# A change to a kernel

A Trainium2 kernel in raw Bass. Each change is traced through the code before it is run; then its result is given, and at the end why.

## The inputs

The reference program's inputs, by name, type and shape:

~~~text
L0_attn_hidden_states: float32 [4, 1024, 256]
L0_attn_ln_weight: float32 [256]
L0_attn_in_proj_w: float32 [1216, 256]
L0_attn_conv_w: float32 [640, 4]
L0_attn_conv_b: float32 [640]
L0_attn_dt_bias: float32 [64]
L0_attn_A_log: float32 [64]
L0_attn_D: float32 [64]
L0_attn_norm_weight: float32 [512]
L0_attn_out_proj_w: float32 [256, 512]
L0_ffn_gate_w: float32 [64, 256]
L0_ffn_experts_w1: float32 [64, 176, 256]
L0_ffn_experts_w2: float32 [64, 256, 176]
L0_ffn_shared_gate_up: float32 [704, 256]
L0_ffn_shared_down: float32 [256, 352]
~~~

## The kernel

This version passes the check below. Parts that the changes do not touch are left out, as marked.

~~~python
import numpy as np
import concourse.bass as bass
from concourse import mybir
from contextlib import ExitStack, contextmanager
F32 = mybir.dt.float32
ALU = mybir.AluOpType
ACT = mybir.ActivationFunctionType
B, T, H = 4, 1024, 256
CI, NS, NH, P = 512, 64, 64, 8
TAPS, CH = 4, 32
EPS = 1e-5
TILE = 128
NT = B * T // TILE
HALF = TILE // 2
PAIRS = B // 2
KH = H // 128
XB = CI // 128
NB = XB + 1
CT = TILE // CH
HQ = 4
HG = NH // HQ
GT = 4
NG = NT // GT
NE, EI, TOPK = 64, 176, 6
EK = EI // 2
SI = 2 * EI
SB = -(-SI // 128)
REGION = B * T + 128
BLANK = REGION // 32
# ... lines 30 to 33 left out
LEAD = 4
def done(n, back=0):
    return n + 1 + LEAD - back
def wait_alone(eng, sem, value, passed):
    eng.wait_ge(sem, value)
    eng.sem_inc(passed, 1)
@contextmanager
def loop_semaphores(nc, names):
    with ExitStack() as ctx:
        sems = {name: ctx.enter_context(nc.semaphore(name)) for name in names.split()}
        with nc.Block() as block:
            @block.vector
            def _(dve):
                for s in sems.values():
                    dve.sem_inc(s, LEAD)
        yield sems
        with nc.Block() as block:
            @block.vector
# ... lines 52 to 309 stand in the diff
             "s0 s1 decayed0 state0 decayed1 state1 "
             "y_scaled y_both y_gated y_sq out_done ms_eps rms xl attn x_loaded0 x_loaded1 pool_passed")
    with loop_semaphores(nc, names) as s, ExitStack() as ctx:
        def sb(name, shape):
# ... lines 314 to 326 stand in the diff
        v = sb("v", [128, 2, CT, HG, CH])
        m = v
# ... lines 329 to 340 stand in the diff
        pa, pb, pc, pd, pg, ph = (bank(f"bank_{k}") for k in ("xbc", "bc", "out", "x", "diag", "off"))
        ring = [bank("ring0"), bank("ring1")]
        parts = (range(0, 2), range(2, NB))
# ... lines 344 to 381 stand in the diff
                return [res["tokT"][:, bass.ds(n, 1), k, :].rearrange("p a b -> p (a b)") for k in range(KH)]
            def project_xbc(n, part):
                xt = tokens(n)
                pe.wait_ge(s[("gate", "cb_masked")[part]], done(n, 1))
                for b in parts[part]:
                    for k in range(KH):
                        last = nc.tensor.matmul(projected[b], c["w_xbc"][:, k, b * 128:(b + 1) * 128], xt[k],
                                                start=(k == 0), stop=(k == KH - 1))
                last.then_inc(s[("proj_x0", "proj_xbc")[part]], 1)
            def project_gate(n):
                xt = tokens(n)
                pe.wait_ge(s["tap0"], done(n))
                for b in range(XB):
                    for k in range(KH):
                        last = nc.tensor.matmul(pa[:, b * 128:(b + 1) * 128], c["w_gate"][:, k, b * 128:(b + 1) * 128],
                                                xt[k], start=(k == 0), stop=(k == KH - 1))
                last.then_inc(s["proj_gate"], 1)
            def turn(n, q):
                xbc = cv[:, q].rearrange("p a b c -> p a (b c)")
                pe.wait_ge(s["xbc"], done(n))
                nc.tensor.transpose(pb[:, 0:128], xbc[:, XB, :], c["ident"][:]).then_inc(s["turned_bc"], 1)
                pe.wait_ge(s["e_exp"], done(n, 1))
                for b in range(XB):
                    last = nc.tensor.transpose(pd[:, b * 128:(b + 1) * 128], xbc[:, b, :], c["ident"][:])
                last.then_inc(s["turned_x"], 1)
# ... lines 407 to 413 left out
            def decay_sums(n, q, chunks):
                pe.wait_ge(s["masked_dA"], done(n))
                for ch in chunks:
                    if ch >= 2:
                        pe.wait_ge(s[f"m{ch - 2}"], done(n))
                    else:
                        pe.wait_ge(s[f"state{ch}"], done(n, 1))
                    nc.tensor.matmul(ring[ch % 2][:], c["later"][:], v[:, q, ch].rearrange("p a b -> p (a b)"),
                                     start=True, stop=True).then_inc(s[f"d{ch}"], 1)
# ... lines 423 to 429 left out
            def within_chunks(n, q, chunks):
# ... lines 431 to 437 left out
                for ch in chunks:
                    pe.wait_ge(s[f"m{ch}"], done(n))
# ... lines 440 to 446 left out
            def states(n, q, j):
# ... lines 448 to 456 left out
                for b in range(2):
                    ch, rows = 2 * b + j, slice(CH * (2 * b + j), CH * (2 * b + j) + CH)
# ... lines 459 to 465 left out
                    last = nc.tensor.matmul(pc[:, 0:H], y[:, q, b * 128:(b + 1) * 128], c["w_out"][:, b, :],
                                            start=(b == 0), stop=(b == XB - 1))
                pe.wait_ge(s["y_sq"], done(n))
                for b in range(XB):
                    last = nc.tensor.matmul(pc[:, H:H + 1], ysq[:, q, b * 128:(b + 1) * 128], c["ones"][:, 0:1],
                                            start=(b == 0), stop=(b == XB - 1))
# ... lines 472 to 506 left out
        def _(act):
            def newest_tap(n, q):
                act.wait_ge(s["taps_halo"], done(n, 2))
                act.wait_ge(s["xbc"], done(n, 1))
                for blocks, ready, sem in zip(parts, ("proj_x0", "proj_xbc"), ("tap0", "tap1")):
                    act.wait_ge(s[ready], done(n))
                    for b in blocks:
                        src = projected[b].rearrange("p (a t) -> p a t", a=2)
                        nc.scalar.activation(xw[:, q, b, :, TAPS - 1:], src, ACT.Copy)
                        last = nc.scalar.activation(acc[:, b], src, ACT.Identity,
                                                    bias=c["conv_b"][:, b:b + 1], scale=c["conv_w"][:, b, TAPS - 1:TAPS])
# ... lines 518 to 594 left out
            def rms(n, q):
                pool.wait_ge(s["ms_eps"], done(n))
                nc.gpsimd.tensor_tensor(small[:, q, 1:2], small[:, q, 0:1], c["minus_half"][:, 0:1], ALU.pow)\
                    .then_inc(s["rms"], 1)
# ... lines 599 to 693 left out
            def mean_square(n, q):
                dve.wait_ge(s["out_done"], done(n))
                nc.vector.tensor_scalar(small[:, q, 0:1], pc[:, H:H + 1], 1.0 / CI, EPS, ALU.mult, ALU.add)\
                    .then_inc(s["ms_eps"], 1)
# ... lines 698 to 700 left out
                nc.vector.scalar_tensor_tensor(res["attn"][:, bass.ds(n, 1), :].rearrange("p a b -> p (a b)"),
                                               pc[:, 0:H], small[:, q, 1:2], xl[:, q], ALU.mult, ALU.add)\
# ... lines 703 to 742 left out
def route(nc, once, c, tok, x_tiles, xm_rows, places):
# ... lines 744 to 747 left out
    with loop_semaphores(nc, names) as s, ExitStack() as ctx:
        def sb(name, shape, dt=F32):
            return ctx.enter_context(nc.sbuf_tensor(name, shape, dt))
        xin = sb("p3_x", [128, 2, GT, H])
# ... lines 752 to 754 left out
        st = sb("p3_st", [128, 2, 2, GT, 6])
        mv = sb("p3_mv", [128, 2, 2, GT, 2])
        small = sb("p3_small", [128, 2, 12, GT])
# ... lines 758 to 763 left out
        runs = tok["run"]
# ... lines 765 to 770 left out
        banks = [ctx.enter_context(nc.psum_tensor(f"p3_bank{k}", [128, 512], F32)) for k in range(8)]
        turn, rt, gbank, ubank, cnt = banks[0:2], banks[2], banks[3:5], banks[5:7], banks[7]
        blocks = [(b, min(128, SI - 128 * b)) for b in range(SB)]
        cleared = once("route_cleared")
        with nc.Block() as block:
            @block.vector
            def _(dve):
                nc.vector.memset(runs[:], 0.0).then_inc(cleared, 1)
                dve.wait_ge(cleared, 1)
        block = ctx.enter_context(nc.Block())
# ... lines 781 to 810 left out
            def nbias(n, q, w, a_rstd, a_nbias):
                dve.wait_ge(s[a_rstd], done(n))
                nc.vector.scalar_tensor_tensor(small[:, q, 3 * w + 2], mv[:, q, w, :, 0], -1.0, small[:, q, 3 * w + 1],
                                               ALU.mult, ALU.mult).then_inc(s[a_nbias], 1)
# ... lines 815 to 933 left out
            def rstd(n, q, w, var, rstd):
                pool.wait_ge(s[var], done(n))
                nc.gpsimd.tensor_tensor(small[:, q, 3 * w + 1], small[:, q, 3 * w], c["minus_half"][:, 0:GT], ALU.pow)\
                    .then_inc(s[rstd], 1)
# ... lines 938 to 1053 left out
                nc.tensor.matmul(cnt[:, 0:GT * NE], c["before"][:], sel[:, q].rearrange("p a b -> p (a b)"),
                                 start=True, stop=False)
# ... lines 1056 to 1081 left out
        def sb(name, shape, dt=F32):
            return ctx.enter_context(nc.sbuf_tensor(name, shape, dt))
# ... lines 1084 to 1090 left out
        one = sb("p4_one", [128, NE])
# ... lines 1092 to 1095 left out
        ps = ctx.enter_context(nc.psum_tensor("p4_ps", [128, NE], F32))
# ... lines 1097 to 1100 left out
        block = ctx.enter_context(nc.Block())
        @block.tensor
        def _(pe):
            nc.tensor.matmul(ps[:], c["all"][:], tok["run"][:], start=True, stop=True).then_inc(counted, 1)
            for j in range(J):
                pe.wait_ge(listed_loaded[j], 16)
                nc.tensor.transpose(ps_rows[:, 128 * j:128 * j + 128], listed[:, j], c["ident"][:]).then_inc(rows_turned, 1)
# ... lines 1108 to 1157 left out
            then(nc.vector.tensor_copy(tok["rows"][:, 0:MAXT].rearrange("p (t j) -> p j t", j=J),
                                       ps_rows[:].rearrange("p (j t) -> p j t", j=J)))
        @block.gpsimd
        def _(pool):
            scatter_group(nc, tok, 1, range(GT))
            pool.wait_ge(tok["scattered"][1], 16 * GT * TOPK * (NG // 2))
            for j in range(J):
                pool.wait_ge(pages_ready, j + 1)
                pool.indirect_dma_start(listed[:, j], None, places.rearrange("(a b) o -> a (b o)", b=128),
                                        bass.IndirectOffsetOnAxis(ap=page[:, j:j + 1], axis=0)).then_inc(listed_loaded[j], 16)
        @block.scalar
        def _(act):
            act.wait_ge(experts_ready, J)
            act.dma_start(tab_dram.rearrange("(p j) -> p j", p=128), expert[:]).then_inc(experts_stored, 16)
            act.wait_ge(experts_stored, 16)
            act.dma_start(tok["tile"][:, 0:MAXT], tab_dram[None, :]).then_inc(experts_loaded, 16)
            act.wait_ge(experts_loaded, 16)
def experts(nc, once, c, tok, dram, xm_rows, y_rows):
    WIDE = 4
    x_loaded = [once(f"expert_x_loaded{q}") for q in range(WIDE)]
# ... lines 1178 to 1180 left out
    with loop_semaphores(nc, names) as s, ExitStack() as ctx:
        def sb(name, shape, dt=F32):
            return ctx.enter_context(nc.sbuf_tensor(name, shape, dt))
# ... lines 1184 to 1195 left out
        block = ctx.enter_context(nc.Block())
# ... lines 1197 to 1236 left out
            def turn(n, q, it):
                pe.wait_ge(x_loaded[q], 16 * it + 16)
                for k in range(KH):
                    last = nc.tensor.transpose(ps_x[q % 2][:, k * TILE:(k + 1) * TILE], xe[:, q, k * 128:(k + 1) * 128],
                                               c["ident"][:])
                last.then_inc(s["turned"], 1)
# ... lines 1243 to 1283 left out
                nc.vector.tensor_copy(idx[:, q], tok["rows"][:, bass.ds(n, 1)]).then_inc(s["rows"], 1)
            def keep_xT(n, q):
                dve.wait_ge(s["turned"], done(n))
                dve.wait_ge(s["h"], done(n, 2))
                nc.vector.tensor_copy(xT[:, q % 2], ps_x[q % 2][:, 0:KH * TILE]).then_inc(s["xT"], 1)
# ... lines 1289 to 1310 left out
        def _(act):
# ... lines 1312 to 1335 left out
def combine(nc, once, c, tok, y_rows, out):
# ... lines 1337 to 1341 left out
    with loop_semaphores(nc, names) as s, ExitStack() as ctx:
        def sb(name, shape, dt=F32):
            return ctx.enter_context(nc.sbuf_tensor(name, shape, dt))
# ... lines 1345 to 1351 left out
        res = sb("p6_res", [128, WIDE, H])
        st = sb("p6_st", [128, WIDE, 6])
        mv = sb("p6_mv", [128, WIDE, 2])
        small = sb("p6_small", [128, WIDE, 4])
        block = ctx.enter_context(nc.Block())
# ... lines 1357 to 1359 left out
        def _(pool):
# ... lines 1361 to 1366 left out
            def rstd(n, q):
                pool.wait_ge(s["var"], done(n))
                nc.gpsimd.tensor_tensor(small[:, q, 1:2], small[:, q, 0:1], c["minus_half"][:, 0:1], ALU.pow)\
                    .then_inc(s["rstd"], 1)
# ... lines 1371 to 1384 left out
        def _(dve):
            def slots(n, q):
# ... lines 1387 to 1390 left out
                for k in range(TOPK):
                    last = nc.vector.scalar_tensor_tensor(junk[:, q, k], c["expert"][:], choice[:, q, k:k + 1],
                                                          tok["shift"][:], ALU.is_equal, ALU.mult,
                                                          accum_out=shift[:, q, k:k + 1])
# ... lines 1395 to 1397 left out
            def sums(n, q, it):
# ... lines 1399 to 1407 left out
                nc.vector.bn_stats(st[:, q], acc[:, q]).then_inc(s["stats"], 1)
                wait_alone(dve, s["stats"], done(n), s["dve_passed"])
                nc.vector.bn_aggr(mv[:, q], st[:, q]).then_inc(s["mean_var"], 1)
                dve.wait_ge(s["mean_var"], done(n))
                nc.vector.tensor_scalar(small[:, q, 0:1], mv[:, q, 1:2], EPS, None, ALU.add).then_inc(s["var"], 1)
            def nbias(n, q):
                dve.wait_ge(s["rstd"], done(n))
                nc.vector.scalar_tensor_tensor(small[:, q, 2:3], mv[:, q, 0:1], -1.0, small[:, q, 1:2],
                                               ALU.mult, ALU.mult).then_inc(s["nbias"], 1)
            def result(n, q, it):
                dve.wait_ge(s["norm"], done(n))
                dve.wait_ge(s[f"stored{q}"], 16 * it + LEAD)
                nc.vector.tensor_tensor(res[:, q], acc[:, q], tile_of(tok["x2"], n), ALU.add).then_inc(s["result"], 1)
# ... lines 1421 to 1443 left out
        def _(act):
            with act.Fori(0, NT // WIDE) as it:
                for q in range(WIDE):
                    n = WIDE * it + q
                    act.wait_ge(s["nbias"], done(n))
                    nc.scalar.activation(acc[:, q], acc[:, q], ACT.Identity, bias=small[:, q, 2:3], scale=small[:, q, 1:2])\
                        .then_inc(s["norm"], 1)
        @block.sync
        def _(sp):
            with sp.Fori(0, NT // WIDE) as it:
                for q in range(WIDE):
                    n = WIDE * it + q
                    sp.wait_ge(s["result"], done(n))
                    sp.dma_start(tile_of(out, n), res[:, q]).then_inc(s[f"stored{q}"], 16)
            for q in range(WIDE):
                sp.wait_ge(s[f"stored{q}"], 16 * (NT // WIDE) + LEAD)
def build(nc, src, dram, out):
    xm_rows = nc.dram_tensor("xm_rows", (B * T + 128, H), F32, kind="Internal").ap()
    places = nc.dram_tensor("places", (NE * REGION, 1), F32, kind="Internal").ap()
    y_rows = nc.dram_tensor("y_rows", (MAXT * 128 + 128, H), F32, kind="Internal").ap()
    tab_dram = nc.dram_tensor("tile_table", (MAXT,), mybir.dt.int32, kind="Internal").ap()
    with ExitStack() as ctx:
        def sb(name, shape, dt=F32):
# ... lines 1467 to 1485 stand in the diff
               "zero": zero,
               "left": sb("left", [1, 1], mybir.dt.int32),
               "xm": attn, "x2": sb("x2", [128, NT, H]), "shared": sb("shared", [128, NT, H]),
               "weight": sb("weight", [128, NT, TOPK]), "slot": sb("slot", [128, NT, TOPK]),
               "choice": sb("choice", [128, NT, TOPK]), "shift": sb("shift", [128, NE]), "rows": sb("rows", [128, MAXT + 8]),
               "run": sb("run", [128, NE]), "tile": sb("tile", [1, MAXT + 4], mybir.dt.int32),
               "freed": sb("freed", [1, NE], mybir.dt.int32), "rounds": sb("rounds", [1, 1], mybir.dt.int32)}
        route(nc, once, c, tok, dram["x"], xm_rows, places)
        tables(nc, once, c, tok, places, tab_dram)
        experts(nc, once, c, tok, dram, xm_rows, y_rows)
        combine(nc, once, c, tok, y_rows, out)
def constants():
    p, l = np.arange(128)[:, None], np.arange(128)[None, :]
    same = (p // CH) == (l // CH)
# ... lines 1500 to 1514 left out
def kernel(L0_attn_hidden_states, L0_attn_ln_weight, L0_attn_in_proj_w, L0_attn_conv_w, L0_attn_conv_b, L0_attn_dt_bias,
# ... lines 1516 to 1521 left out
    def rows(a):
# ... lines 1523 to 1527 left out
    tiles = x.reshape(PAIRS, 2, NT // PAIRS, HALF, H).transpose(1, 3, 2, 0, 4).reshape(128, NT, H)
# ... lines 1529 to 1554 left out
    src = {n: nc.dram_tensor("in_" + n, a.shape, F32, kind="ExternalInput").ap() for n, a in arrays.items()}
    dram = {n: nc.dram_tensor("in_" + n, a.shape, F32, kind="ExternalInput").ap() for n, a in big.items()}
# ... lines 1557 to 1561 left out
~~~

## The check

Each version is built for the chip and then run in the instruction-level simulator with its race detector on. The run must end, and the outputs must be finite and agree with the reference within bounds. A version can fail by a data race, a semaphore race, a deadlock, NaN or inf, wrong values, a read of memory that it has not written, or a refusal by the build. The simulator fills memory that was never written with NaN and refuses most reads of bytes that still belong to an earlier tile.

## Change 1, to the kernel above

~~~diff
--- before.py
+++ after.py
@@ -52,258 +52,279 @@
             def _(dve):
                 for s in sems.values():
                     dve.sem_clear(s)
-def load_constants(nc, sb, once, src):
-    early = ("minus_half", "ident", "ln_w", "w_dt", "dt_bias", "a_log", "later", "whole0", "whole1")
-    c = {name: sb("c_" + name, list(ap.shape), F32) for name, ap in src.items()}
-    loaded, a_exp, late_loaded = once("constants_loaded"), once("a_exp"), once("late_constants_loaded")
-    with nc.Block() as block:
+def prepare(nc, once, c, src, res, kept, x_tiles, places, xm_rows):
+    early = ("ident", "minus_half", "ln_w", "w_dt", "dt_bias", "a_log", "later", "whole0", "whole1")
+    late = ("w_xbc", "w_gate", "conv_b", "conv_w", "until32", "until32q", "until", "ones", "w_out", "norm_w", "skip")
+    later = [name for name in src if name not in early + late]
+    X = 3
+    QT = 8
+    NQ = NT // QT
+    W = QT * NH
+    names = ("early_loaded late_loaded later_loaded cleared blanked w_dt_scaled a_exp weights_scaled "
+             "stats mean_var var scale eps_var rstd nbias kept_stats normed turned kept_xT dt_done dt_kept "
+             "absolute small_exp one_more log correction correction2 softplus dA sums0 sums1 sums2 exps0 exps1 exps2 states_dt halved "
+             "permuted permuted_kept")
+    with ExitStack() as ctx:
+        def sb(name, shape):
+            return ctx.enter_context(nc.sbuf_tensor(name, shape, F32))
+        s = {name: once("p1_" + name) for name in names.split()}
+        x_loaded = [once(f"p1_x_loaded{q}") for q in range(X)]
+        xin = sb("p1_x", [128, X, GT, H])
+        xl = sb("p1_xl", [128, 2, GT, H])
+        st = sb("p1_st", [128, 2, GT, 6])
+        mv = sb("p1_mv", [128, 2, GT, 2])
+        small = sb("p1_small", [128, 2, 4, GT])
+        e = sb("p2_e", [128, NQ, W])
+        u = sb("p2_u", [128, NQ, W])
+        lg = sb("p2_l", [128, NQ, W])
+        ps_turn = [[ctx.enter_context(nc.psum_tensor(f"p1_turn{q}{k}", [128, GT * TILE], F32)) for k in range(KH)]
+                   for q in range(2)]
+        ps_dt = ctx.enter_context(nc.psum_tensor("p1_dt", [128, 2, GT, NH], F32))
+        ps = [ctx.enter_context(nc.psum_tensor(f"p2_sum{k}", [128, W], F32)) for k in range(2)]
+        ps_perm = ctx.enter_context(nc.psum_tensor("p2_perm", [128, CT, QT * HG], F32))
+        block = ctx.enter_context(nc.Block())
+        def piece(name, n):
+            return res[name][:, n * QT:(n + 1) * QT, :].rearrange("p a b -> p (a b)")
+        def group(a, g):
+            return a[:, g * GT:(g + 1) * GT]
         @block.sync
         def _(sp):
-            for name in early:
-                sp.dma_start(c[name][:], src[name]).then_inc(loaded, 16)
-            sp.wait_ge(loaded, 16 * len(early))
-        @block.scalar
-        def _(act):
-            act.wait_ge(loaded, 16 * len(early))
-            nc.scalar.activation(c["a_log"][:], c["a_log"][:], ACT.Exp).then_inc(a_exp, 1)
-            act.wait_ge(a_exp, 1)
-    return c, {name: ap for name, ap in src.items() if name not in early}, late_loaded
-def norm_in(nc, c, res, x_tiles, late, late_loaded):
-    names = ("x_loaded0 x_loaded1 stats mean_var var_eps rstd nbias ln sum_sq ms_eps rms xn turned "
-             "scaled kept dt_done dt_kept kept_stats dve_passed pool_passed")
-    with loop_semaphores(nc, names) as s, ExitStack() as ctx:
-        def sb(name, shape):
-            return ctx.enter_context(nc.sbuf_tensor(name, shape, F32))
-        xin = sb("p1_x", [128, 2, GT, H])
-        xl = sb("p1_xl", [128, 2, GT, H])
-        sq = sb("p1_sq", [128, 2, GT, H])
-        st = sb("p1_st", [128, 2, GT, 6])
-        mv = sb("p1_mv", [128, 2, GT, 2])
-        small = sb("p1_small", [128, 2, 6, GT])
-        xs = sb("p1_xs", [128, 2, KH, GT * TILE])
-        ps_turn = [[ctx.enter_context(nc.psum_tensor(f"p1_turn{q}{k}", [128, GT * TILE], F32)) for k in range(KH)]
-                   for q in range(2)]
-        ps_dt = [ctx.enter_context(nc.psum_tensor(f"p1_dt{q}", [128, GT, NH], F32)) for q in range(2)]
-        block = ctx.enter_context(nc.Block())
-        @block.sync
-        def _(sp):
-            with sp.Fori(0, NG // 2) as it:
-                for q in range(2):
-                    n = 2 * it + q
-                    sp.wait_ge(s["ln"], done(n, 2))
-                    sp.dma_start(xin[:, q], x_tiles[:, bass.ds(n * GT, GT), :]).then_inc(s[f"x_loaded{q}"], 16)
-            for name, ap in late.items():
-                sp.dma_start(c[name][:], ap).then_inc(late_loaded, 16)
+            def load(g):
+                if g >= X:
+                    sp.wait_ge(s["normed"], g - X + 1)
+                sp.dma_start(xin[:, g % X], group(x_tiles, g)).then_inc(x_loaded[g % X], 16)
+            for g in range(X):
+                load(g)
+            for name in late:
+                sp.dma_start(c[name][:], src[name]).then_inc(s["late_loaded"], 16)
+            for g in range(X, NG):
+                load(g)
+            for name in later:
+                sp.dma_start(c[name][:], src[name]).then_inc(s["later_loaded"], 16)
+            parts_of_places = places.rearrange("(a p r) o -> a p (r o)", p=128, r=BLANK)
+            sp.wait_ge(s["cleared"], 1)
+            for part in parts_of_places:
+                sp.dma_start(part, kept["blank"][:]).then_inc(s["blanked"], 16)
+            sp.dma_start(xm_rows[B * T:B * T + 128, :], kept["zero"][:]).then_inc(s["blanked"], 16)
+            sp.wait_ge(s["late_loaded"], 16 * len(late))
+            sp.wait_ge(s["later_loaded"], 16 * len(later))
+            sp.wait_ge(s["blanked"], 16 * (NE * REGION // (128 * BLANK) + 1))
         @block.vector
         def _(dve):
-            def variance(n, q, it):
-                dve.wait_ge(s[f"x_loaded{q}"], 16 * it + 16 + LEAD)
+            def moments(g):
+                q = g % 2
+                dve.wait_ge(x_loaded[g % X], 16 * (g // X + 1))
+                if g >= 2:
+                    dve.wait_ge(s["normed"], g - 1)
                 for t in range(GT):
-                    last = nc.vector.bn_stats(st[:, q, t, :], xin[:, q, t, :])
+                    last = nc.vector.bn_stats(st[:, q, t, :], xin[:, g % X, t, :])
                 last.then_inc(s["stats"], 1)
-                wait_alone(dve, s["stats"], done(n), s["dve_passed"])
+                dve.wait_ge(s["stats"], g + 1)
                 for t in range(GT):
                     last = nc.vector.bn_aggr(mv[:, q, t, :], st[:, q, t, :])
                 last.then_inc(s["mean_var"], 1)
-                dve.wait_ge(s["mean_var"], done(n))
-                nc.vector.tensor_scalar(small[:, q, 0], mv[:, q, :, 1], EPS, None, ALU.add).then_inc(s["var_eps"], 1)
-            def nbias(n, q):
-                dve.wait_ge(s["rstd"], done(n))
+                dve.wait_ge(s["mean_var"], g + 1)
+                nc.vector.tensor_scalar(small[:, q, 0], mv[:, q, :, 1], 1.0 + EPS, EPS * EPS, ALU.mult, ALU.add)\
+                    .then_inc(s["var"], 1)
+                nc.vector.tensor_scalar(small[:, q, 1], mv[:, q, :, 1], EPS, None, ALU.add).then_inc(s["eps_var"], 1)
+            def biases(g):
+                q = g % 2
+                dve.wait_ge(s["scale"], g + 1)
                 nc.vector.scalar_tensor_tensor(small[:, q, 3], mv[:, q, :, 0], -1.0, small[:, q, 2],
                                                ALU.mult, ALU.mult).then_inc(s["nbias"], 1)
-                dve.wait_ge(s["nbias"], done(n))
-                nc.vector.tensor_copy(res["rstd"][:, bass.ds(n * GT, GT)], small[:, q, 2])
-                nc.vector.tensor_copy(res["nbias"][:, bass.ds(n * GT, GT)], small[:, q, 3]).then_inc(s["kept_stats"], 1)
-            def mean_square(n, q):
-                dve.wait_ge(s["sum_sq"], done(n))
-                nc.vector.tensor_scalar(small[:, q, 1], small[:, q, 4], 1.0 / H, EPS, ALU.mult, ALU.add)\
-                    .then_inc(s["ms_eps"], 1)
-            def scale(n, q):
-                dve.wait_ge(s["rms"], done(n))
-                for t in range(GT):
-                    last = nc.vector.tensor_scalar(xl[:, q, t, :], xl[:, q, t, :], small[:, q, 5, t:t + 1],
-                                                   None, ALU.mult)
-                last.then_inc(s["xn"], 1)
-            def add_bias(n, q):
-                dve.wait_ge(s["dt_done"], done(n))
-                nc.vector.tensor_tensor(res["dt"][:, bass.ds(n * GT, GT), :], ps_dt[q][:, :, :],
+                dve.wait_ge(s["rstd"], g + 1)
+                nc.vector.scalar_tensor_tensor(group(res["nbias"], g), mv[:, q, :, 0], -1.0, group(res["rstd"], g),
+                                               ALU.mult, ALU.mult).then_inc(s["kept_stats"], 1)
+            def add_bias(g):
+                dve.wait_ge(s["dt_done"], g + 1)
+                nc.vector.tensor_tensor(group(res["dt"], g), ps_dt[:, g % 2],
                                         c["dt_bias"][:, None, :].to_broadcast([128, GT, NH]),
                                         ALU.add).then_inc(s["dt_kept"], 1)
-            def group_round(n, q, it, ahead=True, behind=True):
-                mean_square(n, q)
-                if ahead:
-                    variance(n + 1, 1 - q, it)
-                scale(n, q)
-                if ahead:
-                    nbias(n + 1, 1 - q)
-                if behind:
-                    add_bias(n - 1, 1 - q)
-            variance(0, 0, 0)
-            nbias(0, 0)
-            group_round(0, 0, 0, behind=False)
-            with dve.Fori(0, NG // 2 - 1) as it:
-                group_round(2 * it + 1, 1, it + 1)
-                group_round(2 * it + 2, 0, it + 1)
-            group_round(NG - 1, 1, None, ahead=False)
-            add_bias(NG - 1, 1)
-        @block.gpsimd
-        def _(pool):
-            def rstd(n, q):
-                pool.wait_ge(s["var_eps"], done(n))
-                nc.gpsimd.tensor_tensor(small[:, q, 2], small[:, q, 0], c["minus_half"][:, 0:GT], ALU.pow)\
-                    .then_inc(s["rstd"], 1)
-            def rms(n, q):
-                pool.wait_ge(s["ms_eps"], done(n))
-                nc.gpsimd.tensor_tensor(small[:, q, 5], small[:, q, 1], c["minus_half"][:, 0:GT], ALU.pow)\
-                    .then_inc(s["rms"], 1)
-            def keep(n, q):
-                wait_alone(pool, s["scaled"], done(n), s["pool_passed"])
-                for k in range(KH):
-                    last = nc.gpsimd.tensor_copy(res["tokT"][:, bass.ds(n * GT, GT), k, :],
-                                                 xs[:, q, k, :].rearrange("p (a b) -> p a b", a=GT))
-                last.then_inc(s["kept"], 1)
-            rstd(0, 0)
-            rms(0, 0)
-            rstd(1, 1)
-            with pool.Fori(0, NG // 2 - 1) as it:
-                for q in (1, 0):
-                    n = 2 * it + 2 - q
-                    rms(n, q)
-                    rstd(n + 1, 1 - q)
-                    keep(n - 1, 1 - q)
-            rms(NG - 1, 1)
-            keep(NG - 2, 0)
-            keep(NG - 1, 1)
-        @block.scalar
-        def _(act):
-            def norm(n, q):
-                act.wait_ge(s["nbias"], done(n))
-                act.wait_ge(s["turned"], done(n, 2))
-                for t in range(GT):
-                    last = nc.scalar.activation(xl[:, q, t, :], xin[:, q, t, :], ACT.Identity,
-                                                bias=small[:, q, 3, t:t + 1], scale=small[:, q, 2, t:t + 1])
-                last.then_inc(s["ln"], 1)
-                act.wait_ge(s["ln"], done(n))
-                for t in range(GT):
-                    last = nc.scalar.activation(sq[:, q, t, :], xl[:, q, t, :], ACT.Square,
-                                                accum_out=small[:, q, 4, t:t + 1])
-                last.then_inc(s["sum_sq"], 1)
-            def scale_turned(n, q):
-                act.wait_ge(s["turned"], done(n))
-                act.wait_ge(s["kept"], done(n, 2))
-                act.wait_ge(s["dt_done"], done(n, 2))
-                for k in range(KH):
-                    last = nc.scalar.activation(xs[:, q, k, :], ps_turn[q][k][:, :], ACT.Identity,
-                                                scale=c["ln_w"][:, k:k + 1])
-                last.then_inc(s["scaled"], 1)
-            norm(0, 0)
-            norm(1, 1)
-            scale_turned(0, 0)
-            with act.Fori(0, NG // 2 - 1) as it:
-                for q in (1, 0):
-                    n = 2 * it + 2 - q
-                    norm(n + 1, 1 - q)
-                    scale_turned(n, q)
-            scale_turned(NG - 1, 1)
-        @block.tensor
-        def _(pe):
-            with pe.Fori(0, NG // 2) as it:
-                for q in range(2):
-                    n = 2 * it + q
-                    pe.wait_ge(s["xn"], done(n))
-                    pe.wait_ge(s["scaled"], done(n, 2))
-                    for k in range(KH):
-                        for t in range(GT):
-                            last = nc.tensor.transpose(ps_turn[q][k][:, t * TILE:(t + 1) * TILE],
-                                                       xl[:, q, t, k * 128:(k + 1) * 128], c["ident"][:])
-                    last.then_inc(s["turned"], 1)
-                    pe.wait_ge(s["scaled"], done(n))
-                    pe.wait_ge(s["dt_kept"], done(n, 2))
-                    for t in range(GT):
-                        for k in range(KH):
-                            last = nc.tensor.matmul(ps_dt[q][:, t, :], xs[:, q, k, t * TILE:(t + 1) * TILE],
-                                                    c["w_dt"][:, k, :], start=(k == 0), stop=(k == KH - 1))
-                    last.then_inc(s["dt_done"], 1)
-def decays(nc, c, res):
-    QT = 8
-    NQ = NT // QT
-    W = QT * NH
-    names = "absolute small_exp one_more log correction correction2 halved softplus dA sums exps states_dt permuted permuted_kept"
-    with loop_semaphores(nc, names) as s, ExitStack() as ctx:
-        def sb(name, shape):
-            return ctx.enter_context(nc.sbuf_tensor(name, shape, F32))
-        e = sb("p2_e", [128, NQ, W])
-        u = sb("p2_u", [128, NQ, W])
-        lg = sb("p2_l", [128, NQ, W])
-        ps = [ctx.enter_context(nc.psum_tensor(f"p2_sum{k}", [128, W], F32)) for k in range(3)]
-        ps_perm = [ctx.enter_context(nc.psum_tensor(f"p2_perm{k}", [128, W], F32)) for k in range(CT)]
-        block = ctx.enter_context(nc.Block())
-        def piece(name, n):
-            return res[name][:, n * QT:(n + 1) * QT, :].rearrange("p a b -> p (a b)")
-        @block.scalar
-        def _(act):
-            for n in range(NQ):
-                nc.scalar.activation(e[:, n], piece("dt", n), ACT.Abs).then_inc(s["absolute"], 1)
-            for n in range(NQ):
-                act.wait_ge(s["absolute"], done(n))
-                nc.scalar.activation(e[:, n], e[:, n], ACT.Exp, scale=-1.0).then_inc(s["small_exp"], 1)
-            for n in range(NQ):
-                act.wait_ge(s["one_more"], done(n))
-                nc.scalar.activation(lg[:, n], u[:, n], ACT.Ln).then_inc(s["log"], 1)
-            for n in range(NQ):
-                act.wait_ge(s["sums"], done(n))
-                for k, name in enumerate(("to_end", "decay0", "decay1")):
-                    last = nc.scalar.activation(piece(name, n), ps[k][:], ACT.Exp)
-                last.then_inc(s["exps"], 1)
-                act.wait_ge(s["permuted"], done(n))
-                for ch in range(CT):
-                    last = nc.scalar.activation(res["dAp"][:, ch, n * QT:(n + 1) * QT, :],
-                                                ps_perm[ch][:, 0:QT * HG].rearrange("p (a b) -> p a b", a=QT),
-                                                ACT.Copy)
-                last.then_inc(s["permuted_kept"], 1)
-        @block.vector
-        def _(dve):
-            for n in range(NQ):
-                dve.wait_ge(s["small_exp"], done(n))
+            def one_more(n):
+                dve.wait_ge(s["small_exp"], n + 1)
                 nc.vector.tensor_scalar(u[:, n], e[:, n], 1.0, None, ALU.add).then_inc(s["one_more"], 1)
-            for n in range(NQ):
+            def softplus(n):
                 z = piece("dt", n)
-                dve.wait_ge(s["log"], done(n))
-                nc.vector.scalar_tensor_tensor(u[:, n], u[:, n], -1.0, e[:, n], ALU.add, ALU.subtract).then_inc(s["correction"], 1)
-                dve.wait_ge(s["correction"], done(n))
+                dve.wait_ge(s["log"], n + 1)
+                nc.vector.scalar_tensor_tensor(u[:, n], u[:, n], -1.0, e[:, n], ALU.add, ALU.subtract)\
+                    .then_inc(s["correction"], 1)
+                dve.wait_ge(s["correction"], n + 1)
                 nc.vector.tensor_tensor(u[:, n], lg[:, n], u[:, n], ALU.subtract).then_inc(s["correction2"], 1)
-                dve.wait_ge(s["correction2"], done(n))
+                dve.wait_ge(s["correction2"], n + 1)
                 nc.vector.scalar_tensor_tensor(z, z, 0.0, u[:, n], ALU.max, ALU.add).then_inc(s["softplus"], 1)
-                dve.wait_ge(s["softplus"], done(n))
+                dve.wait_ge(s["softplus"], n + 1)
+                dve.wait_ge(s["a_exp"], 1)
                 nc.vector.scalar_tensor_tensor(res["dA"][:, n * QT:(n + 1) * QT, :], res["dt"][:, n * QT:(n + 1) * QT, :], -1.0,
                                                c["a_log"][:, None, :].to_broadcast([128, QT, NH]),
                                                ALU.mult, ALU.mult).then_inc(s["dA"], 1)
-            for n in range(NQ):
+            def fold_dt(n):
                 z = piece("dt", n)
-                dve.wait_ge(s["exps"], done(n))
+                dve.wait_ge(s["exps0"], n + 1)
                 nc.vector.scalar_tensor_tensor(piece("to_end", n), piece("to_end", n), 0.25, z, ALU.mult, ALU.mult)\
                     .then_inc(s["states_dt"], 1)
-                dve.wait_ge(s["dA"], done(n))
-                dve.wait_ge(s["states_dt"], done(n))
+                dve.wait_ge(s["dA"], n + 1)
+                dve.wait_ge(s["states_dt"], n + 1)
                 nc.vector.tensor_scalar(z, z, 0.5, None, ALU.mult).then_inc(s["halved"], 1)
+            for g in range(NG + 5):
+                if g < NG:
+                    moments(g)
+                if g == 0:
+                    dve.wait_ge(s["early_loaded"], 16 * len(early))
+                    for k in range(KH):
+                        last = nc.vector.tensor_scalar(c["w_dt"][:, k, :], c["w_dt"][:, k, :], c["ln_w"][:, k:k + 1], None,
+                                                       ALU.mult)
+                    last.then_inc(s["w_dt_scaled"], 1)
+                if 2 <= g < NG + 2:
+                    add_bias(g - 2)
+                if g >= 4 and g % 2 == 0 and g // 2 - 2 < NQ:
+                    one_more(g // 2 - 2)
+                if g < NG:
+                    biases(g)
+                if g in (7, 8):
+                    softplus(g - 7)
+                if g in (9, 10):
+                    fold_dt(g - 9)
+                if g == 11:
+                    softplus(2)
+                    softplus(3)
+                if g == 12:
+                    fold_dt(2)
+                    fold_dt(3)
+            dve.wait_ge(s["weights_scaled"], 1)
+        @block.gpsimd
+        def _(pool):
+            def powers(g):
+                q = g % 2
+                pool.wait_ge(s["var"], g + 1)
+                nc.gpsimd.tensor_tensor(small[:, q, 2], small[:, q, 0], c["minus_half"][:, 0:GT], ALU.pow)\
+                    .then_inc(s["scale"], 1)
+                pool.wait_ge(s["eps_var"], g + 1)
+                nc.gpsimd.tensor_tensor(group(res["rstd"], g), small[:, q, 1], c["minus_half"][:, 0:GT], ALU.pow)\
+                    .then_inc(s["rstd"], 1)
+            nc.gpsimd.memset(kept["blank"][:], float(B * T))
+            nc.gpsimd.memset(kept["zero"][:], 0.0).then_inc(s["cleared"], 1)
+            for name in ("xw", "state", "cx", "xbd"):
+                nc.gpsimd.memset(kept[name][:], 0.0)
+            pool.wait_ge(s["early_loaded"], 16 * len(early))
+            for g in range(NG):
+                powers(g)
+                if g == 2:
+                    pool.wait_ge(s["late_loaded"], 16 * len(late))
+                if g in (2, 3):
+                    k = g - 2
+                    for name in ("w_xbc", "w_gate"):
+                        nc.gpsimd.tensor_scalar(c[name][:, k, :], c[name][:, k, :], c["ln_w"][:, k:k + 1], None, ALU.mult)
+                if g >= 4:
+                    b = g - 4
+                    nc.gpsimd.tensor_scalar(c["w_out"][:, b, :], c["w_out"][:, b, :], c["norm_w"][:, b:b + 1], None, ALU.mult)
+                    last = nc.gpsimd.tensor_scalar(kept["skip_diag"][:, b, :], c["ident"][:], c["skip"][:, b:b + 1], 0.5,
+                                                   ALU.mult, ALU.mult)
+            last.then_inc(s["weights_scaled"], 1)
+        @block.scalar
+        def _(act):
+            def norm(g):
+                q = g % 2
+                act.wait_ge(s["nbias"], g + 1)
+                if g >= 2:
+                    act.wait_ge(s["turned"], g - 1)
+                for t in range(GT):
+                    last = nc.scalar.activation(xl[:, q, t, :], xin[:, g % X, t, :], ACT.Identity,
+                                                bias=small[:, q, 3, t:t + 1], scale=small[:, q, 2, t:t + 1])
+                last.then_inc(s["normed"], 1)
+            def keep_xT(g):
+                act.wait_ge(s["turned"], g + 1)
+                for k in range(KH):
+                    last = nc.scalar.activation(group(res["tokT"], g)[:, :, k, :],
+                                                ps_turn[g % 2][k][:].rearrange("p (a b) -> p a b", a=GT), ACT.Copy)
+                last.then_inc(s["kept_xT"], 1)
+            def small_exp(n):
+                act.wait_ge(s["dt_kept"], 2 * n + 2)
+                nc.scalar.activation(e[:, n], piece("dt", n), ACT.Abs).then_inc(s["absolute"], 1)
+                act.wait_ge(s["absolute"], n + 1)
+                nc.scalar.activation(e[:, n], e[:, n], ACT.Exp, scale=-1.0).then_inc(s["small_exp"], 1)
+            def log(n):
+                act.wait_ge(s["one_more"], n + 1)
+                nc.scalar.activation(lg[:, n], u[:, n], ACT.Ln).then_inc(s["log"], 1)
+            def decay_exps(n):
+                for k, name in enumerate(("to_end", "decay0", "decay1")):
+                    act.wait_ge(s[f"sums{k}"], n + 1)
+                    nc.scalar.activation(piece(name, n), ps[(3 * n + k) % 2][:], ACT.Exp).then_inc(s[f"exps{k}"], 1)
+                act.wait_ge(s["permuted"], n + 1)
+                for ch in range(CT):
+                    last = nc.scalar.activation(res["dAp"][:, ch, n * QT:(n + 1) * QT, :],
+                                                ps_perm[:, ch].rearrange("p (a b) -> p a b", a=QT), ACT.Copy)
+                last.then_inc(s["permuted_kept"], 1)
+            for name in early:
+                act.dma_start(c[name][:], src[name]).then_inc(s["early_loaded"], 16)
+            for g in range(NG + 5):
+                if g < NG:
+                    norm(g)
+                if g == 0:
+                    act.wait_ge(s["early_loaded"], 16 * len(early))
+                    nc.scalar.activation(c["a_log"][:], c["a_log"][:], ACT.Exp).then_inc(s["a_exp"], 1)
+                if 1 <= g < NG + 1:
+                    keep_xT(g - 1)
+                if g >= 3 and g % 2 == 1 and (g - 3) // 2 < NQ:
+                    small_exp((g - 3) // 2)
+                if g in (6, 10):
+                    log((g - 6) // 2)
+                    log((g - 6) // 2 + 1)
+                if g in (8, 9):
+                    decay_exps(g - 8)
+                if g == 12:
+                    decay_exps(2)
+                    decay_exps(3)
         @block.tensor
         def _(pe):
-            for n in range(NQ):
-                pe.wait_ge(s["dA"], done(n))
-                pe.wait_ge(s["exps"], done(n, 1))
-                dA = piece("dA", n)
+            def turn(g):
+                q = g % 2
+                if g == 0:
+                    pe.wait_ge(s["early_loaded"], 16 * len(early))
+                pe.wait_ge(s["normed"], g + 1)
+                if g >= 2:
+                    pe.wait_ge(s["kept_xT"], g - 1)
+                for k in range(KH):
+                    for t in range(GT):
+                        last = nc.tensor.transpose(ps_turn[q][k][:, t * TILE:(t + 1) * TILE],
+                                                   xl[:, q, t, k * 128:(k + 1) * 128], c["ident"][:])
+                last.then_inc(s["turned"], 1)
+            def dt(g):
+                pe.wait_ge(s["kept_xT"], g + 1)
+                pe.wait_ge(s["w_dt_scaled"], 1)
+                if g >= 2:
+                    pe.wait_ge(s["dt_kept"], g - 1)
+                for t in range(GT):
+                    for k in range(KH):
+                        last = nc.tensor.matmul(ps_dt[:, g % 2, t, :], res["tokT"][:, g * GT + t, k, :], c["w_dt"][:, k, :],
+                                                start=(k == 0), stop=(k == KH - 1))
+                last.then_inc(s["dt_done"], 1)
+            def decay_sums(n):
+                pe.wait_ge(s["dA"], n + 1)
                 for k, name in enumerate(("later", "whole0", "whole1")):
-                    last = nc.tensor.matmul(ps[k][:], c[name][:], dA, start=True, stop=True)
-                last.then_inc(s["sums"], 1)
-                pe.wait_ge(s["permuted_kept"], done(n, 1))
+                    i = 3 * n + k
+                    if i >= 2:
+                        pe.wait_ge(s[f"exps{(i - 2) % 3}"], (i - 2) // 3 + 1)
+                    nc.tensor.matmul(ps[i % 2][:], c[name][:], piece("dA", n), start=True, stop=True).then_inc(s[f"sums{k}"], 1)
+                if n:
+                    pe.wait_ge(s["permuted_kept"], n)
                 for ch in range(CT):
                     rows = slice(CH * ch, CH * ch + CH)
                     for h in range(HQ):
-                        src = res["dA"][rows, n * QT:(n + 1) * QT, :].rearrange("p a (g h) -> p a g h", h=HQ)[:, :, :, h]
-                        last = nc.tensor.matmul(ps_perm[ch][CH * h:CH * h + CH, 0:QT * HG], c["ident"][rows, rows], src,
+                        dA = res["dA"][rows, n * QT:(n + 1) * QT, :].rearrange("p a (g h) -> p a g h", h=HQ)[:, :, :, h]
+                        last = nc.tensor.matmul(ps_perm[CH * h:CH * h + CH, ch, :], c["ident"][rows, rows], dA,
                                                 start=True, stop=True)
                 last.then_inc(s["permuted"], 1)
-def scan(nc, once, c, res, x_tiles, late, late_loaded, blank, zero, places, xm_rows):
+            for g in range(NG + 4):
+                if g < NG:
+                    turn(g)
+                if 1 <= g < NG + 1:
+                    dt(g - 1)
+                if g in (7, 8):
+                    decay_sums(g - 7)
+                if g == 11:
+                    decay_sums(2)
+                    decay_sums(3)
+def scan(nc, c, res, kept, x_tiles):
     names = ("proj_x0 proj_xbc proj_gate tap0 tap0_older0 tap0_older1 conv0 tap1 tap1_older0 tap1_older1 conv taps_halo conv_tanh xbc gate_tanh gate turned_x turned_bc moved_bc b_kept "
              "cb_done cb_masked masked_dA stage_dA "
              "d0 d1 d2 d3 e0 e1 e2 e3 m0 m1 m2 m3 x_dt x_dec spread y_diag e_sum e_exp y_off0 y_off1 "
@@ -314,13 +335,13 @@
             return ctx.enter_context(nc.sbuf_tensor(name, shape, F32))
         def bank(name):
             return ctx.enter_context(nc.psum_tensor(name, [128, 512], F32))
-        xw = sb("xw", [128, 2, NB, 2, TAPS - 1 + HALF])
+        xw = kept["xw"]
         acc = sb("acc", [128, NB, 2, HALF])
         th = sb("th", [128, NB, TILE])
         cv = sb("cv", [128, 2, NB, 2, HALF])
         gate = sb("gate", [128, 2, CI])
         gth = gate
-        cx = sb("cx", [128, 2, 2, 2, CH])
+        cx = kept["cx"]
         brep = sb("brep", [128, 2, 2, HQ, CH])
         bn = sb("bn", [128, 2, NS])
         cbm = sb("cbm", [128, 2, CT, CH])
@@ -329,12 +350,12 @@
         dst = sb("dst", [128, 2, CI])
         xdt = sb("xdt", [128, 2, CI])
         xdec = sb("xdec", [128, 2, CI])
-        xbd = sb("xbd", [128, 2, CT, HG, HQ * P])
+        xbd = kept["xbd"]
         et = sb("et", [128, 2, CI])
-        state = sb("state", [128, 2, CI])
+        state = kept["state"]
         y = sb("y", [128, 2, CI])
         ysq = et
-        skip_diag = sb("skip_diag", [128, XB, 128])
+        skip_diag = kept["skip_diag"]
         xin = sb("xin", [128, 2, H])
         xl = sb("xl", [128, 2, H])
         small = sb("small", [128, 2, 4])
@@ -344,38 +365,14 @@
         projected = [pa[:, 0:128], pa[:, 128:256], pb[:, 128:256], pb[:, 256:384], pb[:, 0:128]]
         cb = pb[:, 0:TILE].rearrange("p (b j l) -> p b j l", b=2, j=2)
         off = ph[:].rearrange("p (k b j l) -> p k b j l", k=XB, b=2, j=2)
-        cleared, scaled, blanked = once("scan_cleared"), once("weights_scaled"), once("places_blanked")
-        with nc.Block() as block:
-            @block.vector
-            def _(dve):
-                nc.vector.memset(xw[:], 0.0)
-                nc.vector.memset(state[:], 0.0)
-                nc.vector.memset(cx[:], 0.0)
-                nc.vector.memset(blank[:], float(B * T))
-                nc.vector.memset(zero[:], 0.0)
-                nc.vector.memset(xbd[:], 0.0).then_inc(cleared, 1)
-                dve.wait_ge(late_loaded, 16 * len(late))
-                for b in range(XB):
-                    nc.vector.tensor_scalar(c["w_out"][:, b, :], c["w_out"][:, b, :],
-                                            c["norm_w"][:, b:b + 1], None, ALU.mult)
-                    last = nc.vector.tensor_scalar(skip_diag[:, b, :], c["ident"][:], c["skip"][:, b:b + 1], 0.5,
-                                                   ALU.mult, ALU.mult)
-                last.then_inc(scaled, 1)
-                dve.wait_ge(cleared, 1)
-                dve.wait_ge(scaled, 1)
         block = ctx.enter_context(nc.Block())
         @block.sync
         def _(sp):
-            parts_of_places = places.rearrange("(a p r) o -> a p (r o)", p=128, r=BLANK)
-            for part in parts_of_places:
-                sp.dma_start(part, blank[:]).then_inc(blanked, 16)
-            sp.dma_start(xm_rows[B * T:B * T + 128, :], zero[:]).then_inc(blanked, 16)
             with sp.Fori(0, NT // 2) as it:
                 for q in range(2):
                     n = 2 * it + q
                     sp.wait_ge(s["xl"], done(n, 2))
                     sp.dma_start(xin[:, q], x_tiles[:, bass.ds(n, 1), :].rearrange("p a b -> p (a b)")).then_inc(s[f"x_loaded{q}"], 16)
-            sp.wait_ge(blanked, 16 * (NE * REGION // (128 * BLANK) + 1))
         @block.tensor
         def _(pe):
             def tokens(n):
@@ -1467,19 +1464,21 @@
             return ctx.enter_context(nc.sbuf_tensor(name, shape, dt))
         def once(name):
             return ctx.enter_context(nc.semaphore(name))
-        c, late, late_loaded = load_constants(nc, sb, once, src)
+        c = {name: sb("c_" + name, list(ap.shape)) for name, ap in src.items()}
         tokT = sb("tokT", [128, NT, KH, TILE])
         attn = tokT[:].rearrange("p n k t -> p n (k t)")
-        blank, zero = sb("blank", [128, BLANK]), sb("zero", [128, H])
+        zero = sb("zero", [128, H])
         with ExitStack() as inner:
-            res = {"tokT": tokT, "attn": attn}
+            res, kept = {"tokT": tokT, "attn": attn}, {"zero": zero}
             for name, shape in (("rstd", [128, NT]), ("nbias", [128, NT]), ("dt", [128, NT, NH]), ("dA", [128, NT, NH]),
                                 ("to_end", [128, NT, NH]), ("decay0", [128, NT, NH]), ("decay1", [128, NT, NH]),
                                 ("dAp", [128, CT, NT, HG])):
                 res[name] = inner.enter_context(nc.sbuf_tensor("r_" + name, shape, F32))
-            norm_in(nc, c, res, dram["x"], late, late_loaded)
-            decays(nc, c, res)
-            scan(nc, once, c, res, dram["x"], late, late_loaded, blank, zero, places, xm_rows)
+            for name, shape in (("blank", [128, BLANK]), ("xw", [128, 2, NB, 2, TAPS - 1 + HALF]), ("cx", [128, 2, 2, 2, CH]),
+                                ("xbd", [128, 2, CT, HG, HQ * P]), ("state", [128, 2, CI]), ("skip_diag", [128, XB, 128])):
+                kept[name] = inner.enter_context(nc.sbuf_tensor(name, shape, F32))
+            prepare(nc, once, c, src, res, kept, dram["x"], places, xm_rows)
+            scan(nc, c, res, kept, dram["x"])
         tok = {"places": places, "scatter_to": sb("scatter_to", [128, 2, GT, TOPK], mybir.dt.uint32),
                "own": sb("own", [128, 2, GT]),
                "scattered": [once(f"scattered{q}") for q in range(2)],
~~~

### Trace

1. Hunks in order.
 - `load_constants`, `norm_in` and `decays` become one unrolled `prepare`. It has one block, 42 `once` semaphores starting at 0, `xin` with 3 slots, `xl`/`st`/`mv`/`small` with 2, and PSUM `ps_turn`, `ps_dt`, `ps`, `ps_perm`.
 - `scan` loses `once` and its clearing block. `xw`, `cx`, `xbd`, `state` and `skip_diag` come from `kept`, and the SP blanking moves away.
 - `build` allocates `c`, `zero` and `kept`, then calls `prepare` and `scan`.

2. PSUM space. NT=32, NG=8, NQ=4, W=512. `ps_turn` is four tensors of 512 fp32, so 4 banks. `ps_dt` is 2·4·64=512, 1 bank. `ps` is 2 banks. `ps_perm` is 4·128=512, 1 bank. The total is 8, and it fits. Two packings are new: both halves of `ps_dt` share a bank (before: `p1_dt{q}`, one each), and all four chunks of `ps_perm` share a bank (before: `p2_perm{k}`).

3. Is the folded norm the same value? Before: rstd, then (ms+EPS)^-0.5 with ms=var/(var+EPS). The product is (var(1+EPS)+EPS²)^-0.5, which is `1.0 + EPS, EPS * EPS` followed by the power. `ln_w` moves into `w_dt`, `w_xbc` and `w_gate` along the contraction partitions, where it multiplies the same terms. `res["rstd"]` still holds (var+EPS)^-0.5. The values agree.

4. Input slots. `load(g)` for g=3 waits `normed` ≥ 1, for g=7 ≥ 5: norm(g-3), the last reader, is done. `moments(3)` waits `x_loaded[0]` ≥ 32, `moments(7)` waits `x_loaded[1]` ≥ 48. One DMA per slot semaphore is in flight, so partial counts cannot mix.

5. Small buffers. Pool writes `small[:, q, 2]` for g after `var` ≥ g+1. DVE reaches that after `normed` ≥ g-1, so ACT's norm(g-2) has finished with rows 2 and 3. Rows 0 and 1 are rewritten only after `biases(g-2)` waited `scale` and `rstd`. `xl[q]` is rewritten after `turned` ≥ g-1, and `ps_turn[q]` after `kept_xT` ≥ g-1. These hold for g=2, 5 and 7.

6. Who fills constants before first reads? ACT issues nine early DMAs. DVE, Pool, PE and ACT each wait 144 before `w_dt`, `minus_half`, `ident` and `a_log`. Pool waits `late_loaded` at g=2 before scaling `w_xbc`, and the `w_out` work is at g=4..7. SP waits for `later_loaded` before leaving. `cleared` rides on the `zero` memset behind the `blank` memset, each core working in order on its own 16 partitions. The blank count is 64·4224/16896+1=17, matching the wait. No uninitialised read appears.

7. Deadlock? PE trip 7 issues turn(7), dt(6), then decay_sums(0), whose third matmul waits `exps0` ≥ 1. ACT trip 7 ends with small_exp(2), needing `dt_kept` ≥ 6 from add_bias(5) in DVE trip 7. ACT trip 8 does keep_xT(7), whose turn is already issued, then decay_exps(0). PE then reaches dt(7). DVE trip 8 runs add_bias(6), one_more(2), softplus(1); trip 9 waits `dt_done` ≥ 8, supplied by dt(7). ACT small_exp(3) in trip 9 needs add_bias(7) in DVE trip 9, while fold_dt(0) needs `exps0` ≥ 1 from ACT trip 8. log(2) and log(3) in ACT trip 10 need one_more(2) in DVE trip 8 and one_more(3) in DVE trip 10. Sums 2 and 3 run on PE trip 11, their exps on ACT trip 12, their folds on DVE trip 12. There is no cycle.

8. The two `ps` banks: i=2 waits `exps0` ≥ 1, i=3 waits `exps1` ≥ 1, i=9 waits `exps1` ≥ 3, i=11 waits `exps0` ≥ 4. Each is the read of tile i-2. `ps_perm` waits `permuted_kept` ≥ n. PE against ACT is ordered in both.

9. The `ps_dt` bank: can PE write one half while DVE reads the other? dt(g) waits `dt_kept` ≥ g-1, which covers add_bias(g-2), the same half, and not add_bias(g-1). For g=1..6 another path exists. dt(g) follows turn(g+1), which needs `normed` ≥ g+2, hence `nbias` ≥ g+2, hence DVE's biases(g+1). In DVE trip g+1 `add_bias(g - 1)` stands ahead of `biases(g + 1)`, and the Trainium skill's VectorE page has the next op start when the pipe is empty. Group g=2, for instance: add_bias(1) precedes biases(3), norm(3), turn(3), dt(2). Ordered.

10. The last group, g=7, has no turn(8). dt(7) waits `kept_xT` ≥ 8 and `dt_kept` ≥ 6, and 6 is met by add_bias(5). Between dt(6) and dt(7) stands decay_sums(0), needing `dA` ≥ 1 and `exps0` ≥ 1. `dA` for n=0 comes from softplus(0) in DVE trip 7, ahead of add_bias(6) in trip 8. ACT's decay_exps(0) waits only on PE sums. No wait leads from add_bias(6) to dt(7). PE writes `ps_dt[:, 1]` while DVE may read `ps_dt[:, 0]`: different bytes, same bank, all quadrants. The Trainium skill's PSUM page says such a pair collides at any address in a bank and quadrant. On a likely schedule add_bias(6) follows softplus(0) directly and dt(7) comes after several matmuls and an exponential, so actual overlap is not certain; the order is simply absent.

11. `ps_perm` within PE. For ch=0..3 the operands start at partition 32·ch, so each ch is a different row tile, and for a given h all four write partitions 32h..32h+31 of one bank. The last matmul of ch=0 and the first of ch=1 differ in h (3, then 0), but the array runs tiles concurrently, about 4 ns apart. The Trainium skill's PSUM page says row tiles may not write one bank at once and that software must separate them; nothing stands between these sixteen matmuls. Formerly each ch had its own bank.

12. Accumulation bits. In dt each `start` clears the bank's bits, but its k=0, k=1 pair is adjacent and earlier groups are complete. The `ps_perm` matmuls are single. Values stay right.

13. `scan` hand-over. `state`, `xw`, `cx` and `xbd` are cleared by Pool before the block ends, and `skip_diag` is covered by `weights_scaled`, on which DVE waits. Removed waits on `late_loaded`, `blanked` and `scaled` have successors in `prepare`. Lines of `scan` left out cannot be checked.

14. Weighing. Buffers, counts, values and progress close. What stays open is PSUM bank sharing: add_bias(6) against dt(7) with no ordering path, and the row tiles packed into `ps_perm`. Both are bank conflicts rather than byte overlaps, and the first probably does not overlap in time, so a pass remains quite possible if only real overlaps are reported. The forecast leans to a bank conflict.

Verdict before the run: it fails with a data race (chance of passing: 46 in 100).

### Result

The version failed with a data race.

~~~text
PsumBankConflict: PSUM bank conflict (core 0): PE WRITE(p2_perm) and the earlier PE WRITE(p2_perm) both use PSUM bank 7, partitions 0-31, and nothing orders them: the earlier instruction is PE instruction #124 and engine PE is only synchronized with PE instructions through #121. PSUM collision: two Tensor Engine matmuls from different row tiles (stationary operands at SBUF partitions 0 and 32, tiling mode 32x32) write the same PSUM bank quadrant (partitions 0-31 and 0-31) without ordering. The PE array runs different row tiles of one tiling mode concurrently; on trn2 this is NRT error 1004 (PSUM_COLLISION) at 4 or more fp32 columns per matmul and silently wrong sums at 1-2 columns.
Prior Instruction I-701 :  PE Matmult out=[dt.float32@p2_perm_set:[[512, 32], [1, 128]]] in=[dt.float32@r_dA_set:[[2048, 32], [4, 128]], dt.float32@c_ident_set:[[128, 32], [1, 32]]] start_tensor_calc=True stop_tensor_calc=True tile_size=(32, 32) tile_position=(0, 0) 
Current Instruction I-705 :  PE Matmult out=[dt.float32@p2_perm_set+128:[[512, 32], [1, 128]]] in=[dt.float32@r_dA_set+65536:[[2048, 32], [4, 128]], dt.float32@c_ident_set+4128:[[128, 32], [1, 32]]] start_tensor_calc=True stop_tensor_calc=True tile_size=(32, 32) tile_position=(32, 0) 
~~~

## Trying a fix

Step 11 found it: I-701 and I-705 are `ps_perm` matmuls of ch=0 and ch=1, row tiles 0 and 32, both writing bank 7, partitions 0-31. A completion wait between chunks is needed, since all eight banks are taken. Step 10's unordered `ps_dt` pair is mended too.

~~~diff
--- before.py
+++ after.py
@@ -250,5 +250,5 @@
                     act.wait_ge(s[f"sums{k}"], n + 1)
                     nc.scalar.activation(piece(name, n), ps[(3 * n + k) % 2][:], ACT.Exp).then_inc(s[f"exps{k}"], 1)
-                act.wait_ge(s["permuted"], n + 1)
+                act.wait_ge(s["permuted"], CT * (n + 1))
                 for ch in range(CT):
                     last = nc.scalar.activation(res["dAp"][:, ch, n * QT:(n + 1) * QT, :],
@@ -292,6 +292,6 @@
                 pe.wait_ge(s["kept_xT"], g + 1)
                 pe.wait_ge(s["w_dt_scaled"], 1)
-                if g >= 2:
-                    pe.wait_ge(s["dt_kept"], g - 1)
+                if g:
+                    pe.wait_ge(s["dt_kept"], g)
                 for t in range(GT):
                     for k in range(KH):
@@ -314,5 +314,6 @@
                         last = nc.tensor.matmul(ps_perm[CH * h:CH * h + CH, ch, :], c["ident"][rows, rows], dA,
                                                 start=True, stop=True)
-                last.then_inc(s["permuted"], 1)
+                    last.then_inc(s["permuted"], 1)
+                    pe.wait_ge(s["permuted"], CT * n + ch + 1)
             for g in range(NG + 4):
                 if g < NG:
~~~

Each chunk's last matmul raises `permuted`, and PE waits for it before the next row tile; ACT now waits for 4, 8, 12 and 16. `dt(7)` waits for `add_bias(6)`, which DVE reaches in trip 8 after `dt(6)`, so no cycle arises. No PSUM space is added. The remaining risk is a hazard that this early stop hid, perhaps in the hand-over to the partly unprinted `scan`. Chance of passing: 85 in 100.

The patched version passed the check.

The run confirms that waits between chunks remove the reported conflict; the patched version was not run on a chip. This cures the fault: the row tiles that write `ps_perm` now run one after another. The try calls a completion wait needed because all banks are taken. That is too strict: matmuls that all use one row tile would also avoid this conflict. The wait after `ch` = 3 is more than the bank needs, since `permuted_kept` already guards the next piece. The `dt_kept` hunk orders `dt(7)` after `add_bias(6)`, but no run tested it alone, so the runs do not show its need. That rests on step 10, which finds no ordering path between them.

## Why change 1 failed

The rule is in the message and on the Trainium skill's PSUM page: different row tiles of one tiling mode may not write one bank and quadrant unordered, and TensorE issue order does not help. The kernel before change 1 gave each `ch` its own `p2_perm{k}`. A chip would be harmed too: the page measured error 1004 at 4 or more columns, and these matmuls write 128.

The trace in hindsight. The forecast was right. Step 11 decided it, and it holds.

Step 10 says "`decay_exps(0)` waits only on PE sums"; it also waits `permuted`. That too comes from PE, so its finding stands. Step 9's "start when the pipe is empty" omits the VectorE page's qualification that an op not held starts earlier, so its "Ordered" is not fully supported.

The second suspicion, `add_bias(6)` against `dt(7)` in the `ps_dt` bank, is not settled by the runs: the report names only `p2_perm`, and the patched version makes every `dt(g)` after the first wait for `add_bias(g - 1)`, which also spares it step 9's argument. Step 13 leaves unprinted `scan` lines open; the patched version passed with them as they are.

Step 14's "a pass remains quite possible if only real overlaps are reported" is answered for this TensorE pair by the message, which faults it because nothing orders the two writes.

To carry over. When matmuls that had a PSUM bank each are packed into one bank, compare the start partitions of their stationary operands: different row tiles of one tiling mode writing the same bank and quadrant need a completion order between them, for instance a wait, or operands that use the same row tile.
